# A change to a kernel

A Trainium2 kernel in raw Bass. Each change is traced through the code before it is run; then its result is given, and at the end why.

## The inputs

From the reference program:

~~~python
kernel_name = 'mk_adaln_ffn_d1_seqx_r4_92a0b3'
~~~

The reference program's inputs, by name, type and shape:

~~~text
x: float32 [2, 1024, 256]
cond_512: float32 [2, 128]
L0_cond_weight: float32 [256, 256]
L0_cond_bias: float32 [256]
L0_cond_affine_w: float32 [256, 128]
L0_cond_affine_b: float32 [256]
L0_ffn_gate_w: float32 [256, 8]
L0_ffn_sw_gate: float32 [256, 256]
L0_ffn_sw_up: float32 [256, 256]
L0_ffn_sw_down: float32 [256, 256]
L0_ffn_ew_gate: float32 [8, 256, 256]
L0_ffn_ew_up: float32 [8, 256, 256]
L0_ffn_ew_down: float32 [8, 256, 256]
~~~

## The kernel

This version passes the check below. Parts that the changes do not touch are left out, as marked.

~~~python
from contextlib import ExitStack
import concourse.bass as bass
from concourse import mybir
P = 128
F32 = mybir.dt.float32
F32R = mybir.dt.float32r
BF16 = mybir.dt.bfloat16
I32 = mybir.dt.int32
U32 = mybir.dt.uint32
ALU = mybir.AluOpType
ACT = mybir.ActivationFunctionType
AX_X = mybir.AxisListType.X
CLAMP = 256.0
STYLE_DIM = 128
GAIN = float(STYLE_DIM) ** -0.5
DEMOD_EPS = 1e-8
TOPW_EPS = 1e-20
TOP = 2
OUT_OF_RANGE = float(1 << 20)
FAR_BELOW = -3e38
def adaln_moe_ffn(nc, xT, x_rows, small, ffn_w, out, batches, n_experts):
    T, C = x_rows.shape
    KC = C // P
    F = C
    FFN_W = 2 * F + C
    E = n_experts
    NF = E + 1
    TILES = T // P
    GT = 4
    GROUPS = TILES // GT
    PAIRS = TOP * TILES
    ROUTED = PAIRS + E - 1
    SLOTS = 48
    TURNS = ROUTED // 3
    MAPPED = ROUTED + 3
    FRONT = 9
    BEHIND = FRONT + ROUTED
    STEPS = TILES + ROUTED
    R = 3
    INVERT = 2
    INDICES = 3
    ZR = 6
    LOOP = (FRONT + R, BEHIND - R)
    assert FRONT % R == 0 and ROUTED % R == 0 and KC == 2 and GROUPS == 4 and SLOTS >= ROUTED
    at, col = 0, {}
    for name, n in (("affT", C), ("condT", batches), ("affb", KC), ("bias", KC), ("gate", KC * E), ("WT", KC * C)):
        col[name] = slice(at, at + n)
        at += n
    SMALL = at
    HEAD = col["WT"].start
    y_rows = nc.dram_tensor("y_rows", (T, C), F32).ap()
    z_rows = nc.dram_tensor("z_rows", (TOP * T, C), F32).ap()
    with ExitStack() as ctx:
        def sb(name, shape, dt=F32):
            return ctx.enter_context(nc.sbuf_tensor(name, shape, dt))
        def sem(name):
            return ctx.enter_context(nc.semaphore(name))
        def sems(name, n):
            return [sem(f"{name}{i}") for i in range(n)]
        w_hi = sb("w_hi", [P, NF, KC, FFN_W], F32R)
        w_lo = sb("w_lo", [P, NF, KC, FFN_W], F32R)
        w_raw = sb("w_raw", [P, 2, KC, FFN_W])
# ... lines 63 to 74 left out
        rank = sb("rank", [P, TILES, E])
        below = sb("below", [P, P], BF16)
        ones_b = sb("ones_b", [P, P], BF16)
        member = sb("member", [P, TILES + 1, E], BF16)
# ... lines 79 to 84 left out
        slot_g = sb("slot_g", [P, SLOTS], U32)
        slot_s = sb("slot_s", [P, SLOTS], U32)
        less = sb("less", [P, TILES, E])
        picked = sb("picked", [P, TOP, TILES])
        w_pair = sb("w_pair", [P, TOP, TILES])
        with ExitStack() as stage1:
            ws1 = lambda name, shape, dt=F32: stage1.enter_context(nc.sbuf_tensor(name, shape, dt))
# ... lines 92 to 97 left out
            x_raw = ws1("x_raw", [P, 2, KC, GT * P])
            x_mod = ws1("x_mod", [P, 2, KC, GT * P])
            y_row = ws1("y_row", [P, 2, GT, C])
        prob = sb("prob", [P, TILES, E])
        tmp = sb("tmp", [P, TILES, E])
        hit = sb("hit", [P, TOP, TILES, E])
        posh = sb("posh", [P, TOP, TILES, E])
        stat = sb("stat", [P, 5, TILES])
        e_pair = sb("e_pair", [P, TOP, TILES])
        tiles_i = sb("tiles_i", [P, E], I32)
        pos = sb("pos", [P, PAIRS])
# ... lines 109 to 119 left out
        bank = [ctx.enter_context(nc.psum_tensor(f"bank{i}", [P, 512], F32)) for i in range(8)]
        gu = bank[0:R]
        t1_ps = bank[3][:, 0:C].rearrange("p (k m) -> p k m", k=KC)
        t2_ps = bank[4][:, 0:C].rearrange("p (k m) -> p k m", k=KC)
        z_ps = bank[5][:, 0:C]
        logit_bank = bank[6]
        logit_ps = logit_bank[:, 0:TILES * E].rearrange("p (t e) -> p t e", t=TILES)
        misc_ps = bank[7]
        style_ps = misc_ps[:, 0:KC * batches].rearrange("p (k b) -> p k b", k=KC)
        demod_ps = misc_ps[:, KC * batches:2 * KC * batches].rearrange("p (k b) -> p k b", k=KC)
        BEFORE, SLOT_AT = 16, 16 + (TILES + 1) * E
# ... lines 131 to 136 left out
        xT_in = [sems("xT_in_even", KC), sems("xT_in_odd", KC)]
        w_in = sems("w_in", 2)
        base_in = sems("base_in", R)
        consts = sem("consts")
        iotas = sem("iotas")
# ... lines 142 to 153 left out
        y_stored = sems("y_stored", 2)
        logit_mm = sem("logit_mm")
        w_hi_done = sem("w_hi_done")
        w_lo_even = sem("w_lo_even")
        w_lo_odd = sem("w_lo_odd")
        rt = sem("rt")
        exp_ready = sem("exp_ready")
        exp_done = sem("exp_done")
        member_done = sem("member_done")
# ... lines 163 to 189 left out
        WT = small_sb[:, col["WT"]].rearrange("p (k o) -> p k o", k=KC)
        gate_w = small_sb[:, col["gate"]].rearrange("p (k e) -> p k e", k=KC)
        x_rows_v = x_rows.rearrange("(n p) c -> p n c", p=P)
        out_v = out.rearrange("(n p) c -> p n c", p=P)
        y_v = y_rows.rearrange("(n p) c -> p n c", p=P)
        z_v = z_rows.rearrange("(a n p) c -> p n a c", p=P, a=TOP)
        batch_of = lambda g: g // (GROUPS // batches)
        def routed(n):
            return not isinstance(n, int) or FRONT <= n < BEHIND
        def shared_tile(n):
            return n if n < FRONT else n - ROUTED
        def slot_tile(n):
            return n - FRONT
        def is_step(n):
            return not isinstance(n, int) or n < STEPS
        def walk(eng, iteration):
            for n in range(LOOP[0]):
                iteration(n, n % R, n // R)
            with eng.Fori(LOOP[0] // R, LOOP[1] // R) as turn:
                for j in range(R):
                    iteration(turn * R + j, j, turn)
            for n in range(LOOP[1], STEPS):
                iteration(n, n % R, n // R)
        def wait_split(eng, f):
            eng.wait_ge(w_lo_even, f // 2 + 1)
            if f >= 1:
                eng.wait_ge(w_lo_odd, (f + 1) // 2)
        block = ctx.enter_context(nc.Block())
        @block.sync
        def _(sp):
            def load_x(g):
                for k in range(KC):
                    if g >= 2:
                        sp.wait_ge(x_scaled, (g - 2) * KC + k + 1)
                    sp.dma_start(x_raw[:, g % 2, k, :], xT[g, k]).then_inc(xT_in[g % 2][k], 16)
            def store_y(g):
                sp.wait_ge(rows_copied, 2 * g + 2)
                sp.dma_start(y_v[:, g * GT:(g + 1) * GT, :], y_row[:, g % 2, :, :]).then_inc(y_stored[g % 2], 16)
            sp.dma_start(small_sb[:, 0:HEAD], small[:, 0:HEAD]).then_inc(head_in, 16)
            sp.dma_start(small_sb[:, HEAD:SMALL], small[:, HEAD:SMALL]).then_inc(W_in, 16)
            for g in range(GROUPS):
                load_x(g)
            for g in range(GROUPS):
                store_y(g)
            for slot in range(R):
                sp.wait_ge(z_out[slot], 16 * (ROUTED // R))
            def load_z(t):
                if t >= ZR:
                    sp.wait_ge(fin2, t - ZR + 1)
                sp.dma_start(z_in[:, t % ZR, :, :], z_v[:, t, :, :]).then_inc(z_back[t % ZR], 16)
            def store(t):
                sp.wait_ge(fin2, t + 1)
                sp.dma_start(out_v[:, t, :], base_rows[:, t, :]).then_inc(stored, 16)
            for t in range(ZR):
                load_z(t)
            for t in range(TILES):
                store(t)
                if t + ZR < TILES:
                    load_z(t + ZR)
            sp.wait_ge(stored, 16 * TILES)
        @block.gpsimd
        def _(pool):
# ... lines 252 to 259 left out
                pool.memset(rank[:, :, e:e + 1], float(E - e))
            pool.memset(ones_b[:, :], 1.0)
            pool.memset(member[:, TILES, :], 0.0)
            pool.memset(picked[:, 0, :], 0.0)
            pool.memset(escan[:, :, :], 0.0).then_inc(iotas, 1)
            pool.iota(iota_map[:, :], [[1, MAPPED]], base=0, channel_multiplier=0,
                      allow_small_or_imprecise_dtypes=True)
# ... lines 267 to 273 left out
            def split_w(f):
                pool.wait_ge(w_in[f % 2], 16 * (f // 2 + 1))
                pool.wait_ge(w_hi_done, f + 1)
                pool.tensor_tensor(w_lo[:, f, :, :], w_raw[:, f % 2, :, :], f32(w_hi[:, f, :, :]),
                                   ALU.subtract).then_inc(w_lo_even, 1)
            pool.iota(iota_row[:, :, :], [[1, P], [0, PAIRS]], base=0, channel_multiplier=0,
                      allow_small_or_imprecise_dtypes=True).then_inc(iotas, 1)
            split_w(0)
            pool.iota(iota_slot[:, :, :], [[1, SLOTS], [0, PAIRS]], base=0, channel_multiplier=0,
                      allow_small_or_imprecise_dtypes=True).then_inc(iotas, 1)
            split_w(2)
            split_w(4)
            def shared_lo(n):
                pool.wait_ge(xT_hi_done, n + 1)
                pool.tensor_tensor(xT_s[:, n % R, 1, :, :], base[:, shared_tile(n), :, :],
                                   f32(xT_s[:, n % R, 0, :, :]), ALU.subtract).then_inc(shared_lo_done, 1)
            def add_shared(n):
                t = shared_tile(n)
                pool.wait_ge(z_read, n + 1)
                pool.wait_ge(base_in[t % R], 16 * (t // R + 1))
                pool.tensor_tensor(base_rows[:, t, :], z_sb[:, n % R, :], base_rows[:, t, :],
                                   ALU.add).then_inc(shared_added, 1)
            def gather(n):
                r = slot_tile(n)
                if r >= R:
                    pool.wait_ge(t1_mm, r - R + 1)
                pool.indirect_dma_start(x_in_sb[:, n % R, :], None, y_rows,
                                        bass.IndirectOffsetOnAxis(ap=slot_g[:, r:r + 1], axis=0)
                                        ).then_inc(gathered[n % R], 16)
            def scatter(n):
                pool.wait_ge(z_read, n + 1)
                r = slot_tile(n)
                pool.indirect_dma_start(z_rows, bass.IndirectOffsetOnAxis(ap=slot_s[:, r:r + 1], axis=0),
                                        z_sb[:, n % R, :], None, bounds_check=TOP * T - 1,
                                        oob_is_err=False).then_inc(z_out[n % R], 16)
            for n in range(R):
                shared_lo(n)
            for n in range(STEPS):
                if is_step(n + 3) and not routed(n + 3):
                    shared_lo(n + 3)
                if n + 2 * R < BEHIND and n >= FRONT:
# ... lines 315 to 321 left out
                if n == INDICES + 1:
                    pool.wait_ge(slots_done, 1)
                    for slot in range(2):
                        pool.wait_ge(y_stored[slot], 16 * (GROUPS // 2))
                    for m in range(FRONT, FRONT + R):
                        gather(m)
                    split_w(8)
                if FRONT - R <= n < FRONT:
                    gather(n + 2 * R)
                if n == FRONT - 1:
                    pool.wait_ge(slots_done, 2)
        @block.scalar
        def _(act):
            act.wait_ge(consts, 1)
            act.activation(warm[:, :], ones[:, :], ACT.Sqrt)
            def load_w(f):
                if f >= 2:
                    act.wait_ge(w_hi_done, f - 1)
                    wait_split(act, f - 2)
                act.dma_start(w_raw[:, f % 2, :, :], ffn_w[f]).then_inc(w_in[f % 2], 16)
            def split_w(f):
                act.wait_ge(w_in[f % 2], 16 * (f // 2 + 1))
                act.copy(w_hi[:, f, :, :], w_raw[:, f % 2, :, :]).then_inc(w_hi_done, 1)
                if 1 <= f < 7:
                    load_w(f + 1)
            def bias_y(g):
                for k in range(KC):
                    act.wait_ge(cond_mm, g * KC + k + 1)
                    act.activation(base[:, g * GT:(g + 1) * GT, k, :],
                                   y_ps[g % 2][k][:, :].rearrange("p (t m) -> p t m", t=GT), ACT.Identity,
                                   bias=biasT[:, k:k + 1],
                                   scale=demod[:, k, batch_of(g):batch_of(g) + 1]).then_inc(y_biased, 1)
            def copy_rows(g):
                if g >= 2:
                    act.wait_ge(y_stored[g % 2], 16 * (g // 2))
                for h in range(2):
                    act.wait_ge(rows_mm, 2 * g + h + 1)
                    act.copy(y_row[:, g % 2, 2 * h:2 * h + 2, :],
                             rows_ps[h][:, :].rearrange("p (t c) -> p t c", t=2)).then_inc(rows_copied, 1)
            for k in range(KC):
                act.wait_ge(xT_in[0][k], 16)
            load_w(0)
            load_w(1)
            act.wait_ge(demod_done, 1)
            act.activation(dem[:, 1, :, :], dem[:, 0, :, :], ACT.Sqrt).then_inc(demod_sqrt, 1)
            act.wait_ge(demod_done, 5)
            bias_y(0)
            split_w(0)
            bias_y(1)
            split_w(1)
            copy_rows(0)
            split_w(2)
            bias_y(2)
            split_w(3)
            copy_rows(1)
            split_w(4)
            bias_y(3)
            split_w(5)
            copy_rows(2)
            copy_rows(3)
            def xT_hi(n, slot):
                if routed(n):
                    act.wait_ge(t1_mm, slot_tile(n) + 1)
                    source = t1_ps
                else:
                    act.wait_ge(y_clipped, GROUPS)
                    source = base[:, shared_tile(n), :, :]
                if not isinstance(n, int) or n >= R:
                    act.wait_ge(gu_mm, n - R + 1)
                act.copy(xT_s[:, slot, 0, :, :], source).then_inc(xT_hi_done, 1)
            def silu(n, slot):
                act.wait_ge(gu_mm, n + 1)
                if not isinstance(n, int) or n >= R:
                    act.wait_ge(product_done, n - R + 1)
                act.activation(hidden[:, 0, slot, :], gu[slot][:, 0:F], ACT.Silu).then_inc(silu_done, 1)
            def load_base(n):
                t = shared_tile(n)
                act.wait_ge(shared_lo_done, t + 1)
                if t >= R:
                    act.wait_ge(shared_added, t - R + 1)
                act.dma_start(base_rows[:, t, :], x_rows_v[:, t, :]).then_inc(base_in[t % R], 16)
            def aT_hi(n):
                act.wait_ge(t2_mm, n + 1)
                act.copy(aT[:, 0, :, :], t2_ps).then_inc(aT_hi_done, 1)
            def read_z(n, slot, turn):
                act.wait_ge(down_mm, n + 1)
                if not isinstance(n, int) or FRONT + R <= n < BEHIND + R:
                    act.wait_ge(z_out[slot], (turn - FRONT // R) * 16)
                elif n >= R:
                    act.wait_ge(shared_added, shared_tile(n - R) + 1)
                act.copy(z_sb[:, slot, :], z_ps).then_inc(z_read, 1)
            def iteration(n, slot, turn):
                aT_hi(n)
                if is_step(n + 3):
                    xT_hi(n + 3, slot)
                if is_step(n + 2):
                    silu(n + 2, (slot + 2) % R)
                    if not routed(n + 2):
                        load_base(n + 2)
                read_z(n, slot, turn)
                if isinstance(n, int) and n in (0, 2, 4):
                    split_w(6 + n // 2)
                if isinstance(n, int) and n == 3:
                    load_w(8)
                if isinstance(n, int) and n == FRONT - R - 1:
                    act.wait_ge(exp_ready, 2)
                    act.activation(prob[:, :, :], less[:, :, :], ACT.Exp).then_inc(exp_done, 1)
                    act.activation(e_pair[:, :, :], picked[:, :, :], ACT.Exp).then_inc(exp_done, 1)
            for n in range(R):
                xT_hi(n, n)
            silu(0, 0)
            silu(1, 1)
            load_base(0)
            load_base(1)
            walk(act, iteration)
        @block.vector
        def _(dve):
            count = [0]
            def link(ins):
                count[0] += 1
                ins.then_inc(rt, 1)
                dve.wait_ge(rt, count[0])
            def scale_x(g):
                for k in range(KC):
                    dve.wait_ge(xT_in[g % 2][k], 16 * (g // 2 + 1))
                    if g >= 2:
                        dve.wait_ge(cond_mm, (g - 1) * KC)
                    dve.tensor_scalar(x_mod[:, g % 2, k, :], x_raw[:, g % 2, k, :],
                                      styles[:, k, batch_of(g):batch_of(g) + 1], None,
                                      ALU.mult).then_inc(x_scaled, 1)
            def clip_y(g):
                dve.wait_ge(y_biased, (g + 1) * KC)
                dve.tensor_scalar(base[:, g * GT:(g + 1) * GT, :, :], base[:, g * GT:(g + 1) * GT, :, :],
                                  CLAMP, -CLAMP, ALU.min, ALU.max).then_inc(y_clipped, 1)
            def split_w(f):
                dve.wait_ge(w_in[f % 2], 16 * (f // 2 + 1))
                dve.wait_ge(w_hi_done, f + 1)
                dve.tensor_tensor(w_lo[:, f, :, :], w_raw[:, f % 2, :, :], f32(w_hi[:, f, :, :]),
                                  ALU.subtract).then_inc(w_lo_odd, 1)
            dve.wait_ge(head_in, 16)
            dve.wait_ge(style_mm, 1)
            for k in range(KC):
# ... lines 464 to 477 left out
            dve.wait_ge(demod_done, 4)
            dve.scalar_tensor_tensor(out=demod[:, :, :], in0=c, scalar=1.5, in1=demod[:, :, :],
                                     op0=ALU.add, op1=ALU.mult).then_inc(demod_done, 1)
            scale_x(1)
            clip_y(0)
            scale_x(2)
            clip_y(1)
            split_w(1)
            scale_x(3)
            clip_y(2)
            split_w(3)
            clip_y(3)
            split_w(5)
            bc = lambda s: s.unsqueeze(2).broadcast_to([P, TILES, E])
            mx, total, key, rsum = (stat[:, i, :] for i in range(4))
            second = picked[:, 1, :]
            def logits_less_max():
                dve.wait_ge(logit_mm, GROUPS)
                link(dve.tensor_reduce(mx, logit_ps, AX_X, ALU.max))
                dve.tensor_tensor(less[:, :, :], logit_ps, bc(mx), ALU.subtract).then_inc(exp_ready, 1)
                dve.wait_ge(exp_ready, 1)
            def lowest(n):
                h = hit[:, n, :, :]
                link(dve.tensor_reduce(key, h, AX_X, ALU.max))
                link(dve.tensor_tensor(h, h, bc(key), ALU.is_equal))
            def pick_first():
                link(dve.scalar_tensor_tensor(out=hit[:, 0, :, :], in0=less[:, :, :], scalar=0.0,
                                              in1=rank[:, :, :], op0=ALU.is_equal, op1=ALU.mult))
                lowest(0)
            def pick_second():
                link(dve.scalar_tensor_tensor(out=tmp[:, :, :], in0=hit[:, 0, :, :], scalar=FAR_BELOW,
                                              in1=less[:, :, :], op0=ALU.mult, op1=ALU.add))
                dve.tensor_reduce(second, tmp[:, :, :], AX_X, ALU.max).then_inc(exp_ready, 1)
                dve.wait_ge(exp_ready, 2)
                link(dve.tensor_tensor(hit[:, 1, :, :], tmp[:, :, :], bc(second), ALU.is_equal))
                link(dve.tensor_tensor(hit[:, 1, :, :], hit[:, 1, :, :], rank[:, :, :], ALU.mult))
                lowest(1)
            def members():
                dve.tensor_tensor(member[:, 0:TILES, :], hit[:, 0, :, :], hit[:, 1, :, :],
                                  ALU.add).then_inc(member_done, 1)
            def pair_weights():
                dve.wait_ge(exp_done, 2)
                link(dve.tensor_reduce(total, prob[:, :, :], AX_X, ALU.add))
                link(dve.tensor_tensor(rsum, e_pair[:, 0, :], e_pair[:, 1, :], ALU.add))
                link(dve.scalar_tensor_tensor(out=rsum, in0=total, scalar=TOPW_EPS, in1=rsum,
                                              op0=ALU.mult, op1=ALU.add))
                link(dve.reciprocal(rsum, rsum))
                dve.tensor_tensor(w_pair[:, :, :], e_pair[:, :, :],
                                  rsum.unsqueeze(1).broadcast_to([P, TOP, TILES]), ALU.mult).then_inc(weights_done, 1)
            def positions():
                H = E // 2
                dve.wait_ge(before_mm, 1)
                link(dve.tensor_scalar(tiles_i[:, :], before_ps[:, TILES, :], float(P - 1), None, ALU.add))
                link(dve.tensor_scalar(tiles_i[:, :], tiles_i[:, :], 7, None, ALU.logical_shift_right))
                link(dve.tensor_copy(escan[:, 0, H:], tiles_i[:, :]))
                es = 0
                for d in (1, 2, 4):
                    link(dve.tensor_tensor(escan[:, 1 - es, H:], escan[:, es, H:], escan[:, es, H - d:H + E - d], ALU.add))
                    es = 1 - es
                first_tile = escan[:, es, H - 1:H + E - 1]
                link(dve.scalar_tensor_tensor(out=tmp[:, :, :], in0=first_tile.unsqueeze(1).broadcast_to([P, TILES, E]),
                                              scalar=float(P), in1=before_ps[:, 0:TILES, :], op0=ALU.mult, op1=ALU.add))
                link(dve.tensor_tensor(posh[:, :, :, :].rearrange("p a t e -> p a (t e)"),
                                       hit[:, :, :, :].rearrange("p a t e -> p a (t e)"),
                                       tmp[:, :, :].rearrange("p t e -> p (t e)").unsqueeze(1).broadcast_to([P, TOP, TILES * E]),
                                       ALU.mult))
                link(dve.tensor_reduce(pos[:, :], posh[:, :, :, :].rearrange("p a t e -> p (a t) e"), AX_X, ALU.add))
                link(dve.tensor_copy(pos_i[:, 0, :], pos[:, :]))
                dve.tensor_scalar(pos_i[:, 1, :], pos_i[:, 0, :], P - 1, None, ALU.bitwise_and)
                link(dve.tensor_scalar(pos_i[:, 2, :], pos_i[:, 0, :], 7, None, ALU.logical_shift_right))
                dve.tensor_copy(pos_lo[:, :], pos_i[:, 1, :])
                link(dve.tensor_copy(pos_hi[:, :], pos_i[:, 2, :]))
                return es
            over_slots = lambda m: m.unsqueeze(1).broadcast_to([P, SLOTS, PAIRS])
            def one_hot_tiles():
                link(dve.tensor_tensor(one_hi[:, :, :], iota_slot[:, :, :], over_slots(pos_hi[:, :]), ALU.is_equal))
                dve.tensor_tensor(pay[:, 0, :, :], one_hi[:, :, :], over_slots(iota_pair[:, :]), ALU.mult).then_inc(one_hot_done, 1)
                dve.tensor_scalar(pay[:, 1, :, :], one_hi[:, :, :], part[:, 0:1], None, ALU.mult).then_inc(one_hot_done, 1)
            def one_hot_rows(a, b):
                dve.tensor_tensor(one_lo[:, a:b, :], iota_row[:, a:b, :],
                                  pos_lo[:, :].unsqueeze(1).broadcast_to([P, b - a, PAIRS]),
                                  ALU.is_equal).then_inc(one_hot_done, 1)
            def slot_indices():
                for slot in range(2):
                    dve.wait_ge(y_stored[slot], 16 * (GROUPS // 2))
                dve.wait_ge(slots_mm, 1)
                link(dve.tensor_copy(slot_f[:, 1, :], slot_ps[:, 1, :]))
                link(dve.scalar_tensor_tensor(out=slot_f[:, 0, :], in0=slot_ps[:, 0, :], scalar=float(P),
                                              in1=slot_f[:, 1, :], op0=ALU.mult, op1=ALU.add))
                link(dve.tensor_scalar(slot_f[:, 2, :], slot_f[:, 0, :], float(T + P), float(-T), ALU.is_ge, ALU.mult))
                link(dve.scalar_tensor_tensor(out=slot_f[:, 2, :], in0=slot_f[:, 0, :], scalar=float(-P),
                                              in1=slot_f[:, 2, :], op0=ALU.add, op1=ALU.add))
                dve.tensor_scalar(slot_g[:, :], slot_f[:, 2, :], 0.0, None, ALU.max).then_inc(slots_done, 1)
                link(dve.tensor_scalar(slot_f[:, 3, :], slot_f[:, 0, :], float(P), OUT_OF_RANGE, ALU.is_lt, ALU.mult))
                dve.scalar_tensor_tensor(out=slot_s[:, :], in0=slot_f[:, 0, :], scalar=float(-P),
                                         in1=slot_f[:, 3, :], op0=ALU.add, op1=ALU.add).then_inc(slots_done, 1)
            def expert_map(es):
                H = E // 2
                link(dve.tensor_tensor(emap_c[:, :, :], iota_map[:, :].unsqueeze(2).broadcast_to([P, MAPPED, E]),
                                       escan[:, es, H:].unsqueeze(1).broadcast_to([P, MAPPED, E]), ALU.is_ge))
                link(dve.tensor_reduce(emap_f[:, :], emap_c[:, :, :], AX_X, ALU.add))
                link(dve.tensor_scalar(emap_f[:, :], emap_f[:, :], float(E - 1), 1.0, ALU.min, ALU.add))
                at_step = lambda j: emap_f[:, (j // R) * R:(j // R) * R + ROUTED].rearrange(
                    "p (t r) -> p t r", r=R)[:, :, j % R]
                link(dve.scalar_tensor_tensor(out=packs[:, 0, :], in0=at_step(4), scalar=16.0, in1=at_step(3),
                                              op0=ALU.mult, op1=ALU.add))
                link(dve.scalar_tensor_tensor(out=packs[:, 1, :], in0=packs[:, 0, :], scalar=16.0, in1=at_step(2),
                                              op0=ALU.mult, op1=ALU.add))
                link(dve.scalar_tensor_tensor(out=packs[:, 0, :], in0=packs[:, 1, :], scalar=16.0, in1=at_step(1),
                                              op0=ALU.mult, op1=ALU.add))
                dve.scalar_tensor_tensor(out=packs_i[:, :], in0=packs[:, 0, :], scalar=16.0, in1=at_step(0),
                                         op0=ALU.mult, op1=ALU.add).then_inc(emap_done, 1)
            def xT_lo(n, slot):
                dve.wait_ge(xT_hi_done, n + 1)
                dve.tensor_tensor(xT_s[:, slot, 1, :, :], t1_ps, f32(xT_s[:, slot, 0, :, :]),
                                  ALU.subtract).then_inc(routed_lo_done, 1)
            def product(n, slot):
                dve.wait_ge(silu_done, n + 1)
                dve.tensor_tensor(hidden[:, 1, slot, :], gu[slot][:, F:2 * F], hidden[:, 0, slot, :],
                                  ALU.mult).then_inc(product_done, 1)
            def aT_lo(n):
                dve.wait_ge(aT_hi_done, n + 1)
                dve.tensor_tensor(aT[:, 1, :, :], t2_ps, f32(aT[:, 0, :, :]), ALU.subtract).then_inc(aT_lo_done, 1)
            def add_choices(t):
# ... lines 602 to 605 left out
                dve.wait_ge(fin1, t + 1)
                dve.scalar_tensor_tensor(out=base_rows[:, t, :], in0=z_in[:, t % ZR, 1, :], scalar=w_pair[:, 1, t:t + 1],
                                         in1=base_rows[:, t, :], op0=ALU.mult, op1=ALU.add).then_inc(fin2, 1)
            es_at = []
            def routing(n):
                if n == 0:
                    es_at.append(positions())
                    one_hot_tiles()
                elif n == 1:
                    dve.wait_ge(iotas, 3)
                    one_hot_rows(0, P // 2)
                    one_hot_rows(P // 2, P)
                elif n == INDICES:
                    slot_indices()
                elif n == INDICES + 1:
                    expert_map(es_at[0])
                    split_w(7)
                elif n == FRONT - 1:
                    pair_weights()
            def iteration(n, slot, turn):
                aT_lo(n)
                if is_step(n + 3) and routed(n + 3):
                    xT_lo(n + 3, slot)
                if is_step(n + 2):
                    product(n + 2, (slot + 2) % R)
                if isinstance(n, int) and n < FRONT:
                    routing(n)
            dve.wait_ge(iotas, 4)
            logits_less_max()
            pick_first()
            pick_second()
            members()
            product(0, 0)
            product(1, 1)
            walk(dve, iteration)
            dve.wait_ge(weights_done, 1)
            for t in range(TILES):
                add_choices(t)
        @block.tensor
        def _(pe):
            def three_pass(out_ap, s_hi, s_lo, m_hi, m_lo, first, last):
                pe.matmul(out_ap, s_hi, m_hi, start=first, stop=False)
                pe.matmul(out_ap, s_hi, m_lo, start=False, stop=False)
                return pe.matmul(out_ap, s_lo, m_hi, start=False, stop=last)
# ... lines 650 to 670 left out
            def rows(g):
                pe.wait_ge(y_clipped, g + 1)
                for h in range(2):
                    if g >= 1:
                        pe.wait_ge(rows_copied, 2 * (g - 1) + h + 1)
                    for j in range(2):
                        for k in range(KC):
                            ins = pe.transpose(rows_ps[h][:, j * C + k * P:j * C + (k + 1) * P],
                                               base[:, g * GT + 2 * h + j, k, :], ident[:, :])
                    ins.then_inc(rows_mm, 1)
            def logits(g):
                for t in range(g * GT, (g + 1) * GT):
                    for k in range(KC):
                        ins = pe.matmul(logit_bank[:, t * E:(t + TILES) * E].rearrange("p (t e) -> p t e", t=TILES),
                                        base[:, t, k, :], gate_w[:, k, :].unsqueeze(1).broadcast_to([P, TILES, E]),
                                        start=(k == 0), stop=(k == KC - 1))
                ins.then_inc(logit_mm, 1)
# ... lines 688 to 705 left out
            def load_pack(routed_turn):
                pe.reg_load(pack, packs_i[0:1, bass.ds(routed_turn, 1)])
            def unpack():
                word = pe.snap(pack)
                return [nc.s_assert_within(pe.snap((word >> (4 * j)) & 15), 1, E,
                                          skip_runtime_bounds_check_because="expert_map() bounds them to 1..E")
                        for j in range(R + 2)]
# ... lines 713 to 738 left out
                                     k == 0, k == KC - 1)
                ins.then_inc(down_mm, 1)
            def prefixes():
                pe.wait_ge(member_done, 1)
                pe.matmul(before_ps, below[:, :], member[:, :, :], start=True, stop=False)
                for t in range(TILES):
                    behind = TILES - t
                    ins = pe.matmul(before_ps[:, t + 1:TILES + 1, :], ones_b[:, :],
                                    member[:, t, :].unsqueeze(1).broadcast_to([P, behind, E]),
                                    start=False, stop=(t == TILES - 1))
                ins.then_inc(before_mm, 1)
# ... lines 750 to 755 left out
            def iteration(n, slot, turn, experts):
                t2(n, slot)
                if is_step(n + 3) and routed(n + 3):
                    t1(n + 3, slot, turn + 1)
                if is_step(n + 2):
                    gate_up(n + 2, (slot + 2) % R, experts[slot + 2])
                if slot == 0 and routed(n) and (not isinstance(n, int) or n + R < FRONT + ROUTED):
                    load_pack(turn - FRONT // R + 1)
                down(n, experts[slot])
            def shared_turn(turn, ahead=None):
                experts = [0] * R + (ahead[0:2] if ahead else [0, 0])
                for j in range(R):
                    if turn * R + j < STEPS:
                        iteration(turn * R + j, j, turn, experts)
            wait_split(pe, 0)
            gate_up(0, 0, 0)
# ... lines 772 to 779 left out
            pe.wait_ge(emap_done, 1)
            load_pack(0)
            experts = unpack()
            wait_split(pe, NF - 1)
            shared_turn(routed_from - 1, experts)
            for j in range(R):
                iteration(FRONT + j, j, routed_from, experts)
# ... lines 787 to 795 left out
_OUT = "out_dram"
def kernel(**inputs):
# ... lines 798 to 802 left out
    B, L, C = x.shape
    E = a["L0_ffn_gate_w"].shape[1]
# ... lines 805 to 807 left out
    both = lambda n: np.concatenate([a["L0_ffn_sw_" + n][None], a["L0_ffn_ew_" + n]], axis=0)
# ... lines 809 to 814 left out
    aps = {n: nc.dram_tensor(n, v.shape, mybir.dt.from_np(v.dtype), kind="ExternalInput").ap()
           for n, v in arrays.items()}
    out = nc.dram_tensor(_OUT, (B * L, C), F32, kind="ExternalOutput").ap()
# ... lines 818 to 821 left out
~~~

## The check

Each version is built for the chip and then run in the instruction-level simulator with its race detector on. The run must end, and the outputs must be finite and agree with the reference within bounds. A version can fail by a data race, a semaphore race, a deadlock, NaN or inf, wrong values, a read of memory that it has not written, or a refusal by the build. The simulator fills memory that was never written with NaN and refuses most reads of bytes that still belong to an earlier tile.

## Change 1, to the kernel above

~~~diff
--- before.py
+++ after.py
@@ -30,7 +30,7 @@
     GROUPS = TILES // GT
     PAIRS = TOP * TILES
     ROUTED = PAIRS + E - 1
-    SLOTS = 48
+    SLOTS = ROUTED + 1
     TURNS = ROUTED // 3
     MAPPED = ROUTED + 3
     FRONT = 9
@@ -40,6 +40,7 @@
     INVERT = 2
     INDICES = 3
     ZR = 6
+    POOL_SPLITS, DVE_SPLITS = (0, 2, 4, 6), (1, 3, 5, 7, 8)
     LOOP = (FRONT + R, BEHIND - R)
     assert FRONT % R == 0 and ROUTED % R == 0 and KC == 2 and GROUPS == 4 and SLOTS >= ROUTED
     at, col = 0, {}
@@ -85,7 +86,10 @@
         slot_g = sb("slot_g", [P, SLOTS], U32)
         slot_s = sb("slot_s", [P, SLOTS], U32)
         less = sb("less", [P, TILES, E])
-        picked = sb("picked", [P, TOP, TILES])
+        prob = sb("prob", [P, TILES, E])
+        tmp = sb("tmp", [P, TILES, E])
+        hit = sb("hit", [P, TOP, TILES, E])
+        stat = sb("stat", [P, 5, TILES])
         w_pair = sb("w_pair", [P, TOP, TILES])
         with ExitStack() as stage1:
             ws1 = lambda name, shape, dt=F32: stage1.enter_context(nc.sbuf_tensor(name, shape, dt))
@@ -98,11 +102,7 @@
             x_raw = ws1("x_raw", [P, 2, KC, GT * P])
             x_mod = ws1("x_mod", [P, 2, KC, GT * P])
             y_row = ws1("y_row", [P, 2, GT, C])
-        prob = sb("prob", [P, TILES, E])
-        tmp = sb("tmp", [P, TILES, E])
-        hit = sb("hit", [P, TOP, TILES, E])
         posh = sb("posh", [P, TOP, TILES, E])
-        stat = sb("stat", [P, 5, TILES])
         e_pair = sb("e_pair", [P, TOP, TILES])
         tiles_i = sb("tiles_i", [P, E], I32)
         pos = sb("pos", [P, PAIRS])
@@ -122,8 +122,8 @@
         t1_ps = bank[3][:, 0:C].rearrange("p (k m) -> p k m", k=KC)
         t2_ps = bank[4][:, 0:C].rearrange("p (k m) -> p k m", k=KC)
         z_ps = bank[5][:, 0:C]
-        logit_bank = bank[6]
-        logit_ps = logit_bank[:, 0:TILES * E].rearrange("p (t e) -> p t e", t=TILES)
+        logit_bank = [bank[6], bank[7], bank[6]]
+        logit_ps = [b[:, 0:TILES * E].rearrange("p (t e) -> p t e", t=TILES) for b in logit_bank]
         misc_ps = bank[7]
         style_ps = misc_ps[:, 0:KC * batches].rearrange("p (k b) -> p k b", k=KC)
         demod_ps = misc_ps[:, KC * batches:2 * KC * batches].rearrange("p (k b) -> p k b", k=KC)
@@ -154,8 +154,8 @@
         y_stored = sems("y_stored", 2)
         logit_mm = sem("logit_mm")
         w_hi_done = sem("w_hi_done")
-        w_lo_even = sem("w_lo_even")
-        w_lo_odd = sem("w_lo_odd")
+        w_lo_pool = sem("w_lo_pool")
+        w_lo_dve = sem("w_lo_dve")
         rt = sem("rt")
         exp_ready = sem("exp_ready")
         exp_done = sem("exp_done")
@@ -193,6 +193,7 @@
         out_v = out.rearrange("(n p) c -> p n c", p=P)
         y_v = y_rows.rearrange("(n p) c -> p n c", p=P)
         z_v = z_rows.rearrange("(a n p) c -> p n a c", p=P, a=TOP)
+        PICKS = (slice(0, 2 * GT), slice(2 * GT, 3 * GT), slice(3 * GT, TILES))
         batch_of = lambda g: g // (GROUPS // batches)
         def routed(n):
             return not isinstance(n, int) or FRONT <= n < BEHIND
@@ -211,9 +212,9 @@
             for n in range(LOOP[1], STEPS):
                 iteration(n, n % R, n // R)
         def wait_split(eng, f):
-            eng.wait_ge(w_lo_even, f // 2 + 1)
-            if f >= 1:
-                eng.wait_ge(w_lo_odd, (f + 1) // 2)
+            eng.wait_ge(w_lo_pool, sum(i <= f for i in POOL_SPLITS))
+            if f >= DVE_SPLITS[0]:
+                eng.wait_ge(w_lo_dve, sum(i <= f for i in DVE_SPLITS))
         block = ctx.enter_context(nc.Block())
         @block.sync
         def _(sp):
@@ -222,15 +223,27 @@
                     if g >= 2:
                         sp.wait_ge(x_scaled, (g - 2) * KC + k + 1)
                     sp.dma_start(x_raw[:, g % 2, k, :], xT[g, k]).then_inc(xT_in[g % 2][k], 16)
+            def load_w(f):
+                if f >= 2:
+                    sp.wait_ge(w_hi_done, f - 1)
+                    wait_split(sp, f - 2)
+                sp.dma_start(w_raw[:, f % 2, :, :], ffn_w[f]).then_inc(w_in[f % 2], 16)
             def store_y(g):
                 sp.wait_ge(rows_copied, 2 * g + 2)
                 sp.dma_start(y_v[:, g * GT:(g + 1) * GT, :], y_row[:, g % 2, :, :]).then_inc(y_stored[g % 2], 16)
             sp.dma_start(small_sb[:, 0:HEAD], small[:, 0:HEAD]).then_inc(head_in, 16)
             sp.dma_start(small_sb[:, HEAD:SMALL], small[:, HEAD:SMALL]).then_inc(W_in, 16)
+            load_x(0)
+            load_x(1)
+            load_w(0)
+            load_w(1)
+            load_x(2)
+            load_x(3)
             for g in range(GROUPS):
-                load_x(g)
-            for g in range(GROUPS):
+                load_w(g + 2)
                 store_y(g)
+            for f in range(GROUPS + 2, NF):
+                load_w(f)
             for slot in range(R):
                 sp.wait_ge(z_out[slot], 16 * (ROUTED // R))
             def load_z(t):
@@ -260,7 +273,6 @@
                 pool.memset(rank[:, :, e:e + 1], float(E - e))
             pool.memset(ones_b[:, :], 1.0)
             pool.memset(member[:, TILES, :], 0.0)
-            pool.memset(picked[:, 0, :], 0.0)
             pool.memset(escan[:, :, :], 0.0).then_inc(iotas, 1)
             pool.iota(iota_map[:, :], [[1, MAPPED]], base=0, channel_multiplier=0,
                       allow_small_or_imprecise_dtypes=True)
@@ -275,14 +287,13 @@
                 pool.wait_ge(w_in[f % 2], 16 * (f // 2 + 1))
                 pool.wait_ge(w_hi_done, f + 1)
                 pool.tensor_tensor(w_lo[:, f, :, :], w_raw[:, f % 2, :, :], f32(w_hi[:, f, :, :]),
-                                   ALU.subtract).then_inc(w_lo_even, 1)
+                                   ALU.subtract).then_inc(w_lo_pool, 1)
             pool.iota(iota_row[:, :, :], [[1, P], [0, PAIRS]], base=0, channel_multiplier=0,
                       allow_small_or_imprecise_dtypes=True).then_inc(iotas, 1)
             split_w(0)
             pool.iota(iota_slot[:, :, :], [[1, SLOTS], [0, PAIRS]], base=0, channel_multiplier=0,
                       allow_small_or_imprecise_dtypes=True).then_inc(iotas, 1)
             split_w(2)
-            split_w(4)
             def shared_lo(n):
                 pool.wait_ge(xT_hi_done, n + 1)
                 pool.tensor_tensor(xT_s[:, n % R, 1, :, :], base[:, shared_tile(n), :, :],
@@ -308,6 +319,7 @@
                                         oob_is_err=False).then_inc(z_out[n % R], 16)
             for n in range(R):
                 shared_lo(n)
+            split_w(4)
             for n in range(STEPS):
                 if is_step(n + 3) and not routed(n + 3):
                     shared_lo(n + 3)
@@ -325,7 +337,6 @@
                         pool.wait_ge(y_stored[slot], 16 * (GROUPS // 2))
                     for m in range(FRONT, FRONT + R):
                         gather(m)
-                    split_w(8)
                 if FRONT - R <= n < FRONT:
                     gather(n + 2 * R)
                 if n == FRONT - 1:
@@ -334,16 +345,9 @@
         def _(act):
             act.wait_ge(consts, 1)
             act.activation(warm[:, :], ones[:, :], ACT.Sqrt)
-            def load_w(f):
-                if f >= 2:
-                    act.wait_ge(w_hi_done, f - 1)
-                    wait_split(act, f - 2)
-                act.dma_start(w_raw[:, f % 2, :, :], ffn_w[f]).then_inc(w_in[f % 2], 16)
             def split_w(f):
                 act.wait_ge(w_in[f % 2], 16 * (f // 2 + 1))
                 act.copy(w_hi[:, f, :, :], w_raw[:, f % 2, :, :]).then_inc(w_hi_done, 1)
-                if 1 <= f < 7:
-                    load_w(f + 1)
             def bias_y(g):
                 for k in range(KC):
                     act.wait_ge(cond_mm, g * KC + k + 1)
@@ -358,25 +362,19 @@
                     act.wait_ge(rows_mm, 2 * g + h + 1)
                     act.copy(y_row[:, g % 2, 2 * h:2 * h + 2, :],
                              rows_ps[h][:, :].rearrange("p (t c) -> p t c", t=2)).then_inc(rows_copied, 1)
-            for k in range(KC):
-                act.wait_ge(xT_in[0][k], 16)
-            load_w(0)
-            load_w(1)
             act.wait_ge(demod_done, 1)
             act.activation(dem[:, 1, :, :], dem[:, 0, :, :], ACT.Sqrt).then_inc(demod_sqrt, 1)
             act.wait_ge(demod_done, 5)
             bias_y(0)
             split_w(0)
             bias_y(1)
+            copy_rows(0)
             split_w(1)
-            copy_rows(0)
+            bias_y(2)
+            copy_rows(1)
             split_w(2)
-            bias_y(2)
             split_w(3)
-            copy_rows(1)
-            split_w(4)
             bias_y(3)
-            split_w(5)
             copy_rows(2)
             copy_rows(3)
             def xT_hi(n, slot):
@@ -419,18 +417,16 @@
                     if not routed(n + 2):
                         load_base(n + 2)
                 read_z(n, slot, turn)
-                if isinstance(n, int) and n in (0, 2, 4):
-                    split_w(6 + n // 2)
-                if isinstance(n, int) and n == 3:
-                    load_w(8)
-                if isinstance(n, int) and n == FRONT - R - 1:
-                    act.wait_ge(exp_ready, 2)
-                    act.activation(prob[:, :, :], less[:, :, :], ACT.Exp).then_inc(exp_done, 1)
-                    act.activation(e_pair[:, :, :], picked[:, :, :], ACT.Exp).then_inc(exp_done, 1)
+                if isinstance(n, int) and n in (1, 3, 4):
+                    split_w({1: 6, 3: 7, 4: 8}[n])
             for n in range(R):
                 xT_hi(n, n)
+            split_w(4)
+            act.wait_ge(exp_ready, len(PICKS))
+            act.activation(prob[:, :, :], less[:, :, :], ACT.Exp).then_inc(exp_done, 1)
             silu(0, 0)
             silu(1, 1)
+            split_w(5)
             load_base(0)
             load_base(1)
             walk(act, iteration)
@@ -457,7 +453,7 @@
                 dve.wait_ge(w_in[f % 2], 16 * (f // 2 + 1))
                 dve.wait_ge(w_hi_done, f + 1)
                 dve.tensor_tensor(w_lo[:, f, :, :], w_raw[:, f % 2, :, :], f32(w_hi[:, f, :, :]),
-                                  ALU.subtract).then_inc(w_lo_odd, 1)
+                                  ALU.subtract).then_inc(w_lo_dve, 1)
             dve.wait_ge(head_in, 16)
             dve.wait_ge(style_mm, 1)
             for k in range(KC):
@@ -478,46 +474,39 @@
             dve.wait_ge(demod_done, 4)
             dve.scalar_tensor_tensor(out=demod[:, :, :], in0=c, scalar=1.5, in1=demod[:, :, :],
                                      op0=ALU.add, op1=ALU.mult).then_inc(demod_done, 1)
-            scale_x(1)
-            clip_y(0)
-            scale_x(2)
-            clip_y(1)
-            split_w(1)
-            scale_x(3)
-            clip_y(2)
-            split_w(3)
-            clip_y(3)
-            split_w(5)
-            bc = lambda s: s.unsqueeze(2).broadcast_to([P, TILES, E])
-            mx, total, key, rsum = (stat[:, i, :] for i in range(4))
-            second = picked[:, 1, :]
-            def logits_less_max():
-                dve.wait_ge(logit_mm, GROUPS)
-                link(dve.tensor_reduce(mx, logit_ps, AX_X, ALU.max))
-                dve.tensor_tensor(less[:, :, :], logit_ps, bc(mx), ALU.subtract).then_inc(exp_ready, 1)
-                dve.wait_ge(exp_ready, 1)
-            def lowest(n):
-                h = hit[:, n, :, :]
-                link(dve.tensor_reduce(key, h, AX_X, ALU.max))
-                link(dve.tensor_tensor(h, h, bc(key), ALU.is_equal))
-            def pick_first():
-                link(dve.scalar_tensor_tensor(out=hit[:, 0, :, :], in0=less[:, :, :], scalar=0.0,
-                                              in1=rank[:, :, :], op0=ALU.is_equal, op1=ALU.mult))
-                lowest(0)
-            def pick_second():
-                link(dve.scalar_tensor_tensor(out=tmp[:, :, :], in0=hit[:, 0, :, :], scalar=FAR_BELOW,
-                                              in1=less[:, :, :], op0=ALU.mult, op1=ALU.add))
-                dve.tensor_reduce(second, tmp[:, :, :], AX_X, ALU.max).then_inc(exp_ready, 1)
-                dve.wait_ge(exp_ready, 2)
-                link(dve.tensor_tensor(hit[:, 1, :, :], tmp[:, :, :], bc(second), ALU.is_equal))
-                link(dve.tensor_tensor(hit[:, 1, :, :], hit[:, 1, :, :], rank[:, :, :], ALU.mult))
-                lowest(1)
-            def members():
-                dve.tensor_tensor(member[:, 0:TILES, :], hit[:, 0, :, :], hit[:, 1, :, :],
-                                  ALU.add).then_inc(member_done, 1)
+            def pick(tiles):
+                n = tiles.stop - tiles.start
+                bc = lambda m: m.unsqueeze(2).broadcast_to([P, n, E])
+                mx, second, key = (stat[:, i, tiles] for i in range(3))
+                first_hit, second_hit = hit[:, 0, tiles, :], hit[:, 1, tiles, :]
+                under, others, ranks = less[:, tiles, :], tmp[:, tiles, :], rank[:, tiles, :]
+                def lowest(h):
+                    link(dve.tensor_reduce(key, h, AX_X, ALU.max))
+                    link(dve.tensor_tensor(h, h, bc(key), ALU.is_equal))
+                dve.wait_ge(logit_mm, tiles.stop // GT)
+                link(dve.tensor_reduce(mx, logit_ps[PICKS.index(tiles)][:, tiles, :], AX_X, ALU.max))
+                dve.tensor_tensor(under, logit_ps[PICKS.index(tiles)][:, tiles, :], bc(mx), ALU.subtract).then_inc(exp_ready, 1)
+                dve.wait_ge(exp_ready, PICKS.index(tiles) + 1)
+                link(dve.scalar_tensor_tensor(out=first_hit, in0=under, scalar=0.0, in1=ranks,
+                                              op0=ALU.is_equal, op1=ALU.mult))
+                lowest(first_hit)
+                link(dve.scalar_tensor_tensor(out=others, in0=first_hit, scalar=FAR_BELOW, in1=under,
+                                              op0=ALU.mult, op1=ALU.add))
+                link(dve.tensor_reduce(second, others, AX_X, ALU.max))
+                link(dve.tensor_tensor(second_hit, others, bc(second), ALU.is_equal))
+                link(dve.tensor_tensor(second_hit, second_hit, ranks, ALU.mult))
+                lowest(second_hit)
+                dve.tensor_tensor(member[:, tiles, :], first_hit, second_hit, ALU.add).then_inc(member_done, 1)
+            over_pairs = lambda m: m.rearrange("p t e -> p (t e)").unsqueeze(1).broadcast_to([P, TOP, TILES * E])
+            hit_flat = hit[:, :, :, :].rearrange("p a t e -> p a (t e)")
             def pair_weights():
-                dve.wait_ge(exp_done, 2)
+                total, rsum = stat[:, 3, :], stat[:, 4, :]
+                dve.wait_ge(exp_done, 1)
                 link(dve.tensor_reduce(total, prob[:, :, :], AX_X, ALU.add))
+                link(dve.tensor_tensor(posh[:, :, :, :].rearrange("p a t e -> p a (t e)"), hit_flat,
+                                       over_pairs(prob[:, :, :]), ALU.mult))
+                link(dve.tensor_reduce(e_pair[:, :, :].rearrange("p a t -> p (a t)"),
+                                       posh[:, :, :, :].rearrange("p a t e -> p (a t) e"), AX_X, ALU.add))
                 link(dve.tensor_tensor(rsum, e_pair[:, 0, :], e_pair[:, 1, :], ALU.add))
                 link(dve.scalar_tensor_tensor(out=rsum, in0=total, scalar=TOPW_EPS, in1=rsum,
                                               op0=ALU.mult, op1=ALU.add))
@@ -537,10 +526,8 @@
                 first_tile = escan[:, es, H - 1:H + E - 1]
                 link(dve.scalar_tensor_tensor(out=tmp[:, :, :], in0=first_tile.unsqueeze(1).broadcast_to([P, TILES, E]),
                                               scalar=float(P), in1=before_ps[:, 0:TILES, :], op0=ALU.mult, op1=ALU.add))
-                link(dve.tensor_tensor(posh[:, :, :, :].rearrange("p a t e -> p a (t e)"),
-                                       hit[:, :, :, :].rearrange("p a t e -> p a (t e)"),
-                                       tmp[:, :, :].rearrange("p t e -> p (t e)").unsqueeze(1).broadcast_to([P, TOP, TILES * E]),
-                                       ALU.mult))
+                link(dve.tensor_tensor(posh[:, :, :, :].rearrange("p a t e -> p a (t e)"), hit_flat,
+                                       over_pairs(tmp[:, :, :]), ALU.mult))
                 link(dve.tensor_reduce(pos[:, :], posh[:, :, :, :].rearrange("p a t e -> p (a t) e"), AX_X, ALU.add))
                 link(dve.tensor_copy(pos_i[:, 0, :], pos[:, :]))
                 dve.tensor_scalar(pos_i[:, 1, :], pos_i[:, 0, :], P - 1, None, ALU.bitwise_and)
@@ -606,20 +593,19 @@
                 dve.wait_ge(fin1, t + 1)
                 dve.scalar_tensor_tensor(out=base_rows[:, t, :], in0=z_in[:, t % ZR, 1, :], scalar=w_pair[:, 1, t:t + 1],
                                          in1=base_rows[:, t, :], op0=ALU.mult, op1=ALU.add).then_inc(fin2, 1)
-            es_at = []
             def routing(n):
                 if n == 0:
-                    es_at.append(positions())
-                    one_hot_tiles()
-                elif n == 1:
-                    dve.wait_ge(iotas, 3)
                     one_hot_rows(0, P // 2)
                     one_hot_rows(P // 2, P)
+                elif n == 1:
+                    split_w(5)
                 elif n == INDICES:
                     slot_indices()
                 elif n == INDICES + 1:
-                    expert_map(es_at[0])
+                    expert_map(es)
                     split_w(7)
+                elif n == INDICES + 2:
+                    split_w(8)
                 elif n == FRONT - 1:
                     pair_weights()
             def iteration(n, slot, turn):
@@ -630,13 +616,23 @@
                     product(n + 2, (slot + 2) % R)
                 if isinstance(n, int) and n < FRONT:
                     routing(n)
+            scale_x(1)
+            clip_y(0)
+            scale_x(2)
+            clip_y(1)
+            scale_x(3)
+            split_w(1)
+            clip_y(2)
             dve.wait_ge(iotas, 4)
-            logits_less_max()
-            pick_first()
-            pick_second()
-            members()
+            pick(PICKS[0])
+            split_w(3)
+            clip_y(3)
+            pick(PICKS[1])
+            pick(PICKS[2])
             product(0, 0)
             product(1, 1)
+            es = positions()
+            one_hot_tiles()
             walk(dve, iteration)
             dve.wait_ge(weights_done, 1)
             for t in range(TILES):
@@ -679,9 +675,12 @@
                                                base[:, g * GT + 2 * h + j, k, :], ident[:, :])
                     ins.then_inc(rows_mm, 1)
             def logits(g):
+                which = [g * GT < tiles.stop for tiles in PICKS].index(True)
+                if which == 2:
+                    pe.wait_ge(exp_ready, 1)
                 for t in range(g * GT, (g + 1) * GT):
                     for k in range(KC):
-                        ins = pe.matmul(logit_bank[:, t * E:(t + TILES) * E].rearrange("p (t e) -> p t e", t=TILES),
+                        ins = pe.matmul(logit_bank[which][:, t * E:(t + TILES) * E].rearrange("p (t e) -> p t e", t=TILES),
                                         base[:, t, k, :], gate_w[:, k, :].unsqueeze(1).broadcast_to([P, TILES, E]),
                                         start=(k == 0), stop=(k == KC - 1))
                 ins.then_inc(logit_mm, 1)
@@ -739,7 +738,7 @@
                                      k == 0, k == KC - 1)
                 ins.then_inc(down_mm, 1)
             def prefixes():
-                pe.wait_ge(member_done, 1)
+                pe.wait_ge(member_done, len(PICKS))
                 pe.matmul(before_ps, below[:, :], member[:, :, :], start=True, stop=False)
                 for t in range(TILES):
                     behind = TILES - t
@@ -765,6 +764,8 @@
             def shared_turn(turn, ahead=None):
                 experts = [0] * R + (ahead[0:2] if ahead else [0, 0])
                 for j in range(R):
+                    if turn * R + j == FRONT - 2:
+                        wait_split(pe, NF - 1)
                     if turn * R + j < STEPS:
                         iteration(turn * R + j, j, turn, experts)
             wait_split(pe, 0)
@@ -780,7 +781,6 @@
             pe.wait_ge(emap_done, 1)
             load_pack(0)
             experts = unpack()
-            wait_split(pe, NF - 1)
             shared_turn(routed_from - 1, experts)
             for j in range(R):
                 iteration(FRONT + j, j, routed_from, experts)
~~~

### Trace

1. The diff, in order:
   - SLOTS goes from 48 to ROUTED+1, and POOL_SPLITS and DVE_SPLITS are added.
   - `picked` goes. `prob`, `tmp`, `hit` and `stat` move ahead of `stage1`. `posh` and `e_pair` stay behind it, in bytes that stage1 frees.
   - Logits use bank 6, 7, 6 by pick, and bank 7 is also `misc_ps`.
   - `w_lo_even`/`w_lo_odd` become `w_lo_pool`/`w_lo_dve`.
   - `load_w` moves from ACT to SP, between `load_x` and `store_y`.
   - Pool's split 4 goes after `shared_lo`, and its split 8 goes away.
   - ACT's splits and copies are reordered, with one early Exp.
   - DVE gets three picks, early `positions` and `one_hot_tiles`, and splits 5 and 8 inside the walk.
   - PE: `logits` may wait `exp_ready`, `prefixes` waits `member_done` 3, and the last split wait moves to step 7.

2. Sizes. GROUPS=4 and GT=4 give TILES=16 and PAIRS=32. The scan `d in (1, 2, 4)` with H=E//2 fits E=8, so ROUTED=39, SLOTS=40, FRONT=9, BEHIND=48, STEPS=55, NF=9. Slot columns 0..38 are used, so 40 suffices. `slot_ps` starts at 16+17*8=152; two rows of 40 end by 232, within 512 columns.

3. Logit banks. PICKS are tiles 0-7, 8-11 and 12-15. Group 2 writes bank 7 from column 64 to at most 11*8+128=216. Could that destroy style or demod values still wanted? Their results feed `styles` and `demod` in SBUF, and group 2's y exists only after `act.wait_ge(demod_done, 5)`. `before_ps` and `slot_ps` are written later, behind `pe.wait_ge(member_done, len(PICKS))`. Within a bank, tile t's matmul writes columns from t*E upward, so tile t's own columns are never overwritten by a later tile.

4. Bank conflicts. Pick 0 waits `logit_mm` 2 and reads bank 6 while PE may write group 2 into bank 7. Group 3 returns to bank 6 only after `pe.wait_ge(exp_ready, 1)`, attached to the `under` subtraction, the last bank 6 read of pick 0; the reduce before it was linked. Pick 1 reads bank 7 while PE writes bank 6. The Trainium skill's rule of guarding PSUM by bank is met. The lines placing `y_ps` and `rows_ps` are left out.

5. Does pick 0 close a cycle? It stands before `clip_y(3)` on DVE and needs logits 0 and 1. Only `rows(3)` needs the fourth clip. The PE lines that interleave rows and logits are left out; group order with `logits(g)` after `rows(g)` gives no cycle. Pick 0 also needs iotas 4, behind Pool's split 0, which needs `w_hi_done` 1 from ACT after `bias_y(0)`.

6. Weight loads on SP. Loads 0 and 1 have no wait. Load 2 needs w_hi 1 and pool 1. Load 3 needs w_hi 2 and dve 1, which DVE's `split_w(1)` gives before the picks. Load 4 needs w_hi 3, pool 2, dve 1, behind `store_y(1)` (`rows_copied` 4). Load 5 needs w_hi 4, pool 2, dve 2. Load 6 needs w_hi 5, pool 3, dve 2. Load 7 needs w_hi 6, pool 3, dve 3. Load 8 needs w_hi 7, pool 4, dve 3. Every overwritten `w_raw` half has had both its copy and its subtraction waited for. Loads of one parity are never in flight together, so `w_in` is unambiguous.

7. ACT before the walk: splits 2 and 3 stand before `bias_y(3)`. Load 3 sits behind `store_y(0)`, which needs only `copy_rows(0)`, already earlier. `copy_rows(2)` needs `store_y(0)` and `copy_rows(3)` needs `store_y(1)`; both precede SP's load 4. Split 4 comes after `xT_hi` 0..2, and Pool reaches its split 4 after matching `shared_lo` calls. The Exp wait for three picks precedes `silu(0)`, while the picks need no silu. This order closes.

8. Walk. ACT copies weight 6 at the end of n=1. Iteration 1 also has `load_base(3)`, waiting `shared_added` 1. Could Pool stop at split 6 before `add_shared(0)`? That call is among left-out lines; a placement before that addition would close a cycle, and nothing printed shows one. Weight 7 is copied at n=3, after DVE's split 5 at n=1 opens load 7. Weight 8 is copied at n=4, after Pool's split 6. DVE takes split 7 at n=4 and split 8 at n=5. PE waits for pool 4 and dve 5 at step 7, whose `gate_up(9)` is the first routed weight use. DVE's n=5 needs PE only through iteration 5.

9. `positions()` now runs before `walk`, waiting `before_mm`. Might PE issue `prefixes` only after step 0? Were it after the whole of `shared_turn(0)`, the old code would hang: PE's `down(2)` wants `aT_lo(2)`, behind old `routing(0)`. `iteration` and `shared_turn` contain no such call. So `prefixes` likely already precedes the first turn, and then the move closes.

10. Overlay. Early `positions` and `one_hot_tiles` write `posh`, `pos` and the one-hot buffers in stage1's old bytes. By then `clip_y(3)` has proved ACT's biasing and PE's cond work finished, and `logit_mm` 4 covers PE's earlier reads in queue order. The remaining live buffer is `y_row`, last in stage1, read by DMA until `y_stored`. The old order wrote these same buffers at n=0 and n=1 with no `y_stored` wait either; new addresses are lower by 512+512+1024+320=2368 bytes, and no buffer ahead of them grew. So they move away from `y_row`. `slot_indices` keeps its `y_stored` waits, and `expert_map` follows it. The picks, which do run during stage1, touch only buffers moved out or declared earlier.

11. Values. `e_pair` becomes the sum over experts of `hit * prob`, equal to the two chosen exponentials. `posh` is reused only after its `positions` reduce was linked, and `prob` is ordered by `exp_done` 1. `stat` rows 3 and 4 are apart from rows 0..2. `tmp` is overwritten by `positions` only after linked reads. `member` tile 16 and `rank` come from Pool under iotas 4, which also replaces the removed iotas 3 wait. Operands keep shapes of the former kind.

12. Space: 2368 bytes leave the overlay for permanent storage, less 128 for `picked` and the SLOTS savings. The total cannot be formed from printed lines.

13. No fault is found. The riskiest new access is group 3's logits back into bank 6, closed by `pe.wait_ge(exp_ready, 1)`; next is the early one-hot overlay, closed by step 10. Residual doubt lies in the left-out call order on Pool and PE and in the space total. The forecast is a pass.

Verdict before the run: it passes the check (chance of passing: 83 in 100).

### Result

The version passed the check.

## Why change 1 passed

A near version failed with a data race:

~~~text
PsumBankConflict: PSUM bank conflict (core 0): DVE READ(bank6) and the earlier PE WRITE(bank6) both use PSUM bank 6, partitions 0-31, and nothing orders them: the earlier instruction is PE instruction #64 and engine DVE is only synchronized with PE instructions through #50.
Prior Instruction I-1525 :  PE Matmult out=[dt.float32@bank6_set+64:[[512, 128], [1, 128]]] in=[dt.float32@small_sb_set+270:[[790, 128], [0, 16], [1, 8]], dt.float32@base_set+2176:[[4096, 128], [1, 128]]] start_tensor_calc=False stop_tensor_calc=True tile_size=(128, 128) tile_position=(0, 0) 
[cut]
~~~

From that version to this one:

~~~diff
--- before.py
+++ after.py
@@ -123,6 +123,6 @@
         t2_ps = bank[4][:, 0:C].rearrange("p (k m) -> p k m", k=KC)
         z_ps = bank[5][:, 0:C]
-        logit_bank = bank[6]
-        logit_ps = logit_bank[:, 0:TILES * E].rearrange("p (t e) -> p t e", t=TILES)
+        logit_bank = [bank[6], bank[7], bank[6]]
+        logit_ps = [b[:, 0:TILES * E].rearrange("p (t e) -> p t e", t=TILES) for b in logit_bank]
         misc_ps = bank[7]
         style_ps = misc_ps[:, 0:KC * batches].rearrange("p (k b) -> p k b", k=KC)
@@ -485,6 +485,6 @@
                     link(dve.tensor_tensor(h, h, bc(key), ALU.is_equal))
                 dve.wait_ge(logit_mm, tiles.stop // GT)
-                link(dve.tensor_reduce(mx, logit_ps[:, tiles, :], AX_X, ALU.max))
-                dve.tensor_tensor(under, logit_ps[:, tiles, :], bc(mx), ALU.subtract).then_inc(exp_ready, 1)
+                link(dve.tensor_reduce(mx, logit_ps[PICKS.index(tiles)][:, tiles, :], AX_X, ALU.max))
+                dve.tensor_tensor(under, logit_ps[PICKS.index(tiles)][:, tiles, :], bc(mx), ALU.subtract).then_inc(exp_ready, 1)
                 dve.wait_ge(exp_ready, PICKS.index(tiles) + 1)
                 link(dve.scalar_tensor_tensor(out=first_hit, in0=under, scalar=0.0, in1=ranks,
@@ -676,7 +676,10 @@
                     ins.then_inc(rows_mm, 1)
             def logits(g):
+                which = [g * GT < tiles.stop for tiles in PICKS].index(True)
+                if which == 2:
+                    pe.wait_ge(exp_ready, 1)
                 for t in range(g * GT, (g + 1) * GT):
                     for k in range(KC):
-                        ins = pe.matmul(logit_bank[:, t * E:(t + TILES) * E].rearrange("p (t e) -> p t e", t=TILES),
+                        ins = pe.matmul(logit_bank[which][:, t * E:(t + TILES) * E].rearrange("p (t e) -> p t e", t=TILES),
                                         base[:, t, k, :], gate_w[:, k, :].unsqueeze(1).broadcast_to([P, TILES, E]),
                                         start=(k == 0), stop=(k == KC - 1))
~~~

The change lets DVE pick experts for tiles 0-7 while PE still produces logits for later groups. The place most easily broken is therefore the logit bank. With one bank, `dve.wait_ge(logit_mm, tiles.stop // GT)` waits for 2 in pick 0, so PE's group 2 matmuls into the same bank are unordered with DVE's reads.

The near version shows this: a DVE read of bank6 against PE instruction #64, with DVE synchronized only through #50. The printed write starts at `bank6_set+64` and reads base at +2176. With 256 elements per tile that is tile 8, k=1, the first tile of group 2; column 8*8=64 agrees. The printed part of the message does not name the DVE instruction; it is likely pick 0's reduce.

Here `logit_bank = [bank[6], bank[7], bank[6]]` sends group 2 to bank 7. Group 3 returns to bank 6 only after `pe.wait_ge(exp_ready, 1)`, which is attached to pick 0's subtraction, its last read of bank 6. Pick 1 reads bank 7 while group 3 writes bank 6.

The deciding rule is that two engines may not touch one bank and quadrant unordered, disjoint columns included. The message and the Trainium skill's PSUM page agree on it.

The trace in hindsight. The forecast was right. Steps 3 and 4 decided it: bank 7 for group 2, then the `exp_ready` wait before bank 6 is reused. Recounts agree: 64 to 216 for group 2's columns, `slot_ps` ending at 232, and 512+512+1024+320=2368 bytes leaving the overlay.

Step 12's "less 128 for `picked`" holds: `picked` is 2*16*4=128 bytes and was permanent. Two details are false, without effect on the forecast. Step 5 says that only `rows(3)` needs the fourth clip, but ACT's `xT_hi` also waits for it with `act.wait_ge(y_clipped, GROUPS)`; that wait stands after `copy_rows(3)`, so no cycle follows. Step 10 gives 2368 bytes for all the early-written buffers, but `stat` stood behind `posh`, so relative to stage1 `posh` moves down by 512+512+1024=2048 bytes and only buffers behind `stat` move by 2368 or more.

Steps 5, 8 and 9 rested on left-out PE and Pool call order, and step 10 on left-out stage1 buffers and an argument from the older order. Step 12 formed no total. The pass settles these doubts for the build and the simulator: space sufficed, no cycle arose and no overlay race was reported. The chip was not run.

To carry over. When a consumer on another engine starts after part of a producer's PSUM groups, check that later groups write a different bank, or wait for the consumer's last read before returning to the same bank, even at disjoint columns.
